# A change to a kernel

A Trainium2 kernel in raw Bass. Each change is traced through the code before it is run; then its result is given, and at the end why.

## The inputs

From the reference program:

~~~python
kernel_name = 'mk_gnn_preln_d2_gnn_r32_e559c8'
~~~

The reference program's inputs, by name, type and shape:

~~~text
x: float32 [512, 1024]
src: int32 [8192]
dst: int32 [8192]
edge_weight: float32 [8192]
L0_gnn_W_hh: float32 [2048, 1024]
L0_gnn_b_hh: float32 [1024]
L0_gnn_W_oo: float32 [2048, 1024]
L0_gnn_b_oo: float32 [1024]
L0_gnn_W_ho: float32 [2048, 1024]
L0_gnn_b_ho: float32 [1024]
L0_gnn_W_a: float32 [1024, 1]
L0_gnn_b_a: float32 [1]
L0_gnn_W_hn: float32 [2048, 1024]
L0_gnn_b_hn: float32 [1024]
L0_gnn_W_on: float32 [2048, 1024]
L0_gnn_b_on: float32 [1024]
L1_gnn_W: float32 [1024, 1024]
L1_gnn_b: float32 [1024]
~~~

## The kernel

This version passes the check below. Parts that the changes do not touch are left out, as marked.

~~~python
from contextlib import ExitStack
import concourse.bass as bass
from concourse import mybir
from concourse.alu_op_type import AluOpType as ALU
ACT = mybir.ActivationFunctionType
AX = mybir.AxisListType
F32, F32R, BF16, F16 = mybir.dt.float32, mybir.dt.float32r, mybir.dt.bfloat16, mybir.dt.float16
F8, U8, I32 = mybir.dt.float8e4, mybir.dt.uint8, mybir.dt.int32
P = 128
EPS = 1e-5
TINY = 1e-30
BIG = float(2 ** 20)
MARK = 64.0
MARK_F8 = 2.0
TILE_HH, TILE_OO = 2, 12
BLOCK_H = 1
def tile_order(T):
    first = 16
    runs = [(0, first, T - first)]
    runs.append((T - first, TILE_OO, first - TILE_OO))
    runs.append((T - TILE_OO, TILE_HH, TILE_OO - TILE_HH))
    runs.append((T - TILE_HH, 0, TILE_HH))
    return runs
class Step:
    def __init__(self, eng, sem):
        self.eng, self.sem, self.n = eng, sem, 0
    def __call__(self, ins):
        self.n += 1
        ins.then_inc(self.sem, 1)
        self.eng.wait_ge(self.sem, self.n)
def build(nc, x, src, dst, edge_w, W_hh, b_hh, W_oo, b_oo, W_ho, b_ho, W_a, b_a, W_hn, b_hn, W_on, b_on,
          W_1, b_1, out):
    N, D = x.shape
    E = src.shape[0]
    B, K, T = N // P, D // P, E // P
    H = D // 2
    CT = 8
    NC = T // CT
    CE = CT * P
    RUNS = tile_order(T)
    TE = T - TILE_HH
    kind_of = lambda i: 0 if i < T - TILE_OO else 1
    kinds = [(W_ho, b_ho), (W_oo, b_oo)]
    UNITS = 2 * len(kinds)
    C_TOP = K * UNITS
    C_HH = C_TOP + 2 * K
# ... lines 47 to 52 stand in the diff
            w, row = kinds[u // 2][0], (u % 2) * D + k * P
        elif C_HH <= c < C_BOT:
            w, row = W_hh, (c - C_HH) * P
        elif c < C_L1:
            bottom = c >= C_BOT
            q, k = (c - (C_BOT if bottom else C_TOP)) // K, c % K
# ... lines 59 to 62 left out
    with ExitStack() as ctx:
        place = [(nc.sbuf_base + 31) // 32 * 32]
        size = {F32: 4, F32R: 4, I32: 4, BF16: 2, F16: 2, U8: 1}
        def sb(name, shape, dt, over=None):
            n = size[dt]
            for d in shape[1:]:
                n *= d
            at = place[0] if over is None else over
            t = nc.alloc_sbuf_tensor_at(name, shape, dt, offset=at)
            if over is None:
                place[0] += (n + 31) // 32 * 32
                assert place[0] <= nc.sbuf_usable_end, (name, place[0])
            return t, at
        def sem(name):
            return ctx.enter_context(nc.semaphore(name))
        banks = ctx.enter_context(nc.psum_tensor("banks", [P, 8 * H], F32))
        bank = [banks[:, i * H:(i + 1) * H] for i in range(8)]
# ... lines 80 to 86 stand in the diff
        out_stage, _ = sb("out_stage", [P, 8, H], F32, over=at)
        w_hi, at = sb("w_hi", [P, 4, D], F32R)
        w_lo, _ = sb("w_lo", [P, 4, D], F32R)
        RING = 4
        pair_size = 2 * (3 + 1) * N * 2
        pick_dst = [sb(f"pick_dst{r}", [P, 2, 3, N], BF16, over=at + r * pair_size)[0] for r in range(RING)]
        pick_src = [sb(f"pick_src{r}", [P, 2, N], BF16, over=at + r * pair_size + 2 * 3 * N * 2)[0]
                    for r in range(RING)]
        member, at = sb("member", [P, B, E], U8)
        hn_hi, _ = sb("hn_hi", [P, B, D], F32R, over=at)
        hn_lo, _ = sb("hn_lo", [P, B, D], F32R, over=at + B * D * 4)
        hf, _ = sb("hf", [P, B, D], F32, over=at + 2 * B * D * 4)
        adjwT, _ = sb("adjwT", [P, B, N], F32, over=at + 3 * B * D * 4)
        ROWS, REPS = 5, 6
        rows, at = sb("rows", [P, ROWS, 2, D], F32)
        dst_rep, _ = sb("dst_rep", [P, REPS, CE], I32, over=at)
        eye, _ = sb("eye", [P, B, N], BF16, over=at + REPS * CE * 4)
        adjT_hi, _ = sb("adjT_hi", [P, B, N], F32R, over=at + ROWS * 2 * D * 4 - 2 * B * N * 4)
        adjT_lo, _ = sb("adjT_lo", [P, B, N], F32R, over=at + ROWS * 2 * D * 4 - B * N * 4)
        h_edge, at = sb("h_edge", [P, 2, TILE_HH, D], F32)
        adj, _ = sb("adj", [P, B, N], F32, over=at)
        wa_rep, _ = sb("wa_rep", [P, D], F32)
        bias, at = sb("bias", [P, 2, D], F32)
        masked, _ = sb("masked", [P, CE], U8)
        lift, at = sb("lift", [P, CE], F32)
        tally, _ = sb("tally", [P, E // 2], U8, over=at)
        ids_row, _ = sb("ids_row", [T, 2, P], I32, over=at)
        ids_rowf, _ = sb("ids_rowf", [T, 3, P], F32, over=at + 2 * P * 4)
        e_part, at_e = sb("e_part", [P, 3, T], F32)
        pair_row, _ = sb("pair_row", [1, 3, T // 2], F32, over=at_e)
        nibble, _ = sb("nibble", [1, T // 8, 4], F32, over=at_e + 3 * T // 2 * 4)
        ident, _ = sb("ident", [P, P], F32)
        node_no, _ = sb("node_no", [P, N], F16)
        zeros, _ = sb("zeros", [P, P], BF16)
        ids_f, _ = sb("ids_f", [P, 3, T], F32)
        ids_i, _ = sb("ids_i", [P, 2, T], I32)
        node_id, _ = sb("node_id", [P, B], F32)
        w_part, _ = sb("w_part", [P, 3, T], F32, over=at_e)
        pair_end, _ = sb("pair_end", [P, T], BF16)
        tile_lo, _ = sb("tile_lo", [T, 2], F32)
        pair_word, _ = sb("pair_word", [1, T // 8], I32)
        w_col, at = sb("w_col", [P, T, 4], BF16)
        part16, _ = sb("part16", [P, T], BF16)
        rest, _ = sb("rest", [P, T], F32, over=at)
        at_w = at
        logit, at = sb("logit", [P, T], F32)
        ex, _ = sb("ex", [P, T], F32, over=at)
        lb, _ = sb("lb", [P, T], F32)
        lifted, _ = sb("lifted", [P, 2, 32], F32)
        liftT, _ = sb("liftT", [P, 2, 32], F32)
        me, _ = sb("me", [P, T], F32, over=at_w + T * 4)
        ba_rep, _ = sb("ba_rep", [P, 1], F32)
        ones_f, _ = sb("ones_f", [P, 1], F32)
        nhalf, _ = sb("nhalf", [P, B], F32)
        stats, _ = sb("stats", [P, B, 2, 6], F32)
        mv, _ = sb("mv", [P, B, 2], F32)
        veps, _ = sb("veps", [P, B], F32)
        rstd, _ = sb("rstd", [P, B], F32)
        count, _ = sb("count", [P, B, 2], F32)
        cmax, _ = sb("cmax", [P, B, NC], F32)
        deg_in, _ = sb("deg_in", [P, B], F32)
        deg_out, _ = sb("deg_out", [P, B], F32)
        wsum, _ = sb("wsum", [P, B], F32)
        w_out, _ = sb("w_out", [P, B], F32)
        f_dst, _ = sb("f_dst", [P, B], F32)
        f_src, _ = sb("f_src", [P, B], F32)
        rden, _ = sb("rden", [P, B], F32)
        mx, _ = sb("mx", [P, B], F32)
        mrest, _ = sb("mrest", [P, B], F32)
        mpart, _ = sb("mpart", [P, B, 3], BF16)
        table = [[nc.dram_tensor(f"table{k}{s}", [N, D], F32, kind="Internal").ap() for s in range(2)]
                 for k in range(3)]
# ... lines 159 to 165 stand in the diff
        bias_in = [sem(f"bias_in{s}") for s in range(2)]
        w_in = [sem(f"w_in{s}") for s in range(SLOTS)]
        stored = [sem(f"stored{s}") for s in range(STAGE)]
        row_in = [sem(f"row_in{s}") for s in range(ROWS)]
        hi_done = sem("hi_done"); lo_done = sem("lo_done"); chunk_used = sem("chunk_used")
        bank_done = sem("bank_done"); evac = sem("evac")
        consts = sem("consts"); own = sem("dve_step"); consts2 = sem("pool_consts_own")
        idsf_ready = sem("idsf_ready"); idsT_ready = sem("idsT_ready"); ids_ready = sem("ids_ready")
        var_ready = sem("var_ready"); rstd_ready = sem("rstd_ready")
        h_pre = sem("h_pre"); h_ready = sem("h_ready"); hT_ready = sem("hT_ready")
        fT_hi_done = sem("fT_hi_done"); fT_lo_done = sem("fT_lo_done")
        member_done = sem("member_done"); count_done = sem("count_done"); edge_done = sem("edge_done")
        lift_ready = sem("lift_ready"); lift_out = sem("lift_out"); lift_in = sem("lift_in"); max_done = sem("max_done")
        pair_ready = sem("pair_ready"); odd_ready = sem("odd_ready"); eye_made = sem("eye_made"); eye_out = sem("eye_out"); src_in = [sem(f"src_in{r}") for r in range(RING)]; own_act = sem("act_step"); adj_done = sem("adj_done"); adj_full = sem("adj_full")
        adj_ready = sem("adj_ready"); adjT_done = sem("adjT_done"); adjwT_ready = sem("adjwT_ready")
        wsum_ready = sem("wsum_ready"); wdeg_ready = sem("wdeg_ready"); fac_ready = sem("fac_ready")
        mpart_ready = sem("mpart_ready"); me_done = sem("me_done"); arg_ready = sem("arg_ready"); ex_ready = sem("ex_ready")
        adjT_hi_done = sem("adjT_hi_done"); adjT_lo_done = sem("adjT_lo_done")
        hn_hi_done = sem("hn_hi_done"); hn_lo_done = sem("hn_lo_done")
        z_done = sem("z_done"); x_again = sem("x_again")
        x2_step = sem("x2_step"); t_ready = sem("t_ready"); out_ready = sem("out_ready")
        out_stored = sem("out_stored")
        TOP, HH, BOT, L1 = UNITS, UNITS + 1, UNITS + 2, UNITS + 3
        first_chunk = {TOP: C_TOP, HH: C_HH, BOT: C_BOT, L1: C_L1}
        done_before = {TOP: 7 * UNITS, HH: 7 * UNITS + 6, BOT: 7 * UNITS + 9, L1: 7 * UNITS + 15}
        def bank_ready(eng, unit, j):
            first, before = first_chunk.get(unit, K * unit), done_before.get(unit, 7 * unit)
            if unit == BOT:
                if j in (1, 7):
                    eng.wait_ge(chunk_used, first + (K if j == 1 else 2 * K))
                else:
                    eng.wait_ge(bank_done, before + max(j, 1))
            elif unit == TOP:
                if j in (1, 7):
                    eng.wait_ge(chunk_used, first + (2 * K if j == 1 else K))
                else:
                    eng.wait_ge(bank_done, before + (j - 1 if j > 1 else 6))
            elif j == (3 if unit == HH else 7):
# ... lines 204 to 228 stand in the diff
                eng.dma_start(lift_row[c, :, a:a + 32], liftT[a:a + CT, c % 2, :]).then_inc(lift_out, 16)
        def fetch_lift(eng, c):
            eng.wait_ge(lift_out, 16 * 4 * (c + 1))
            eng.wait_ge(count_done, 2 * B)
            if c >= 1:
                eng.wait_ge(max_done, B * c)
            eng.dma_start(lift[:, :], lift_row[c].rearrange("t p -> (t p)").partition_broadcast(P)).then_inc(lift_in, 16)
        block = ctx.enter_context(nc.Block())
        AB = ((0, 0), (0, 1), (1, 0))
        fT, wS, hn, adjT = (fT_hi, fT_lo), (w_hi, w_lo), (hn_hi, hn_lo), (adjT_hi, adjT_lo)
        @block.sync
        def _(sp):
            for b in range(B):
                sp.dma_start(xf[:, b, :], x[b * P:(b + 1) * P, :]).then_inc(x_in[b], 16)
            for a, arr in enumerate((src, dst, edge_w)):
                tgt = ids_row[:, a, :] if a < 2 else ids_rowf[:, a, :]
# ... lines 245 to 252 stand in the diff
            LEAD = 7
            for c in range(SLOTS):
                load(c)
            sp.dma_start(wa_rep[:, :], W_a.rearrange("d o -> (d o)").partition_broadcast(P)).then_inc(wa_in, 16)
            sp.dma_start(ba_rep[:, :], b_a.partition_broadcast(P)).then_inc(wa_in, 16)
            load_bias(0, b_ho)
            load_bias(1, b_oo)
            sp.wait_ge(h_ready, B)
            sp.dma_start(h_row.rearrange("(b p) d -> p b d", p=P), xf[:, :, :]).then_inc(h_out, 16)
            for c in range(SLOTS, K + LEAD):
                load(c)
            for u in range(UNITS):
                for j in range(8):
                    e = 8 * u + j
                    sp.wait_ge(evac, e + 1)
                    m, n = j // 2, j % 2
                    sp.dma_start(table[u // 2][u % 2][m * P:(m + 1) * P, n * H:(n + 1) * H],
                                 stage[:, e % STAGE, :]).then_inc(stored[e % STAGE], 16)
# ... lines 271 to 282 stand in the diff
                fetch_lift(sp, c)
            sp.wait_ge(me_done, 1)
            load_bias(5, b_1)
            sp.dma_start(hf[:, :, :], h_row.rearrange("(b p) d -> p b d", p=P)).then_inc(h_back, 16)
            sp.wait_ge(hn_lo_done, B)
            for c in range(C_BOT + SLOTS, C_BOT + K):
                load(c)
            for b in range(B):
                sp.dma_start(hf[:, b, :], x[b * P:(b + 1) * P, :]).then_inc(x_again, 16)
            for c in range(C_BOT + K, C_END):
                load(c)
            for j in range(8):
                m, n = j // 2, j % 2
                sp.wait_ge(out_ready, j + 1)
                sp.dma_start(out[m * P:(m + 1) * P, n * H:(n + 1) * H], out_stage[:, j, :]).then_inc(out_stored, 16)
            sp.wait_ge(out_stored, 16 * 8)
        @block.gpsimd
        def _(pool):
            pool.memset(ident[:, :], 0.0).then_inc(consts2, 1)
            pool.iota(node_no[:, :], [[1, N]], base=0, channel_multiplier=0,
# ... lines 303 to 317 left out
            def fetch(i):
                kind, slot = kind_of(i), i % ROWS
                if i >= ROWS:
                    pool.wait_ge(edge_done, i - ROWS + 1)
                for side in range(2):
                    pool.indirect_dma_start(out=rows[:, slot, side, :], out_offset=None, in_=table[kind][side],
                                            in_offset=bass.IndirectOffsetOnAxis(ap=ids_i[:, side, i:i + 1], axis=0)
# ... lines 325 to 328 left out
            pool.wait_ge(h_out, 16)
            for side in range(2):
                for r in range(TILE_HH):
                    i = TE + r
                    pool.indirect_dma_start(out=h_edge[:, side, r, :], out_offset=None, in_=h_row,
                                            in_offset=bass.IndirectOffsetOnAxis(ap=ids_i[:, side, i:i + 1], axis=0)
                                            ).then_inc(hh_in[side][r], 16)
            def fetch_one_hot(pair, first_pair):
                slot = pair % RING
                if first_pair + pair >= RING:
                    pool.wait_ge(adj_done, first_pair + pair - (RING - 1))
                pool.indirect_dma_start(out=pick_src[slot][:, 0, :], out_offset=None, in_=eye_row,
                                        in_offset=bass.IndirectOffsetOnAxis(ap=ids_i[:, 0, 2 * pair:2 * pair + 1], axis=0)
                                        ).then_inc(src_in[slot], 16)
            tables_stored(0)
            pool.wait_ge(eye_out, 16)
# ... lines 345 to 359 stand in the diff
                fetch_one_hot(pair, T // 2)
            for n in range(B):
                power(2 + n, rstd, veps, var_ready, rstd_ready)
        @block.scalar
        def _(act):
            def dst_rep_load(c):
                i0 = c * CT
                for p0, t0, n in RUNS:
                    a, z = max(i0, p0), min(i0 + CT, p0 + n)
                    if a < z:
                        t = t0 + a - p0
# ... lines 371 to 380 stand in the diff
                act.activation(xf[:, b, :], xf[:, b, :], ACT.Relu).then_inc(h_ready, 1)
            hi(1)
            for f in range(K):
                act.wait_ge(hT_ready, f + 1)
                act.activation(fT_hi[:, f, :], bank[f][:, :], ACT.Copy).then_inc(fT_hi_done, 1)
            hi(2)
            for c in range(REPS):
                dst_rep_load(c)
            hi(3)
            def evacuate(u):
                if u == 0:
                    act.wait_ge(h_out, 16)
                for j in range(8):
# ... lines 394 to 397 left out
                    act.activation(stage[:, e % STAGE, :], bank[j][:, :], ACT.Copy).then_inc(evac, 1)
            def count_nodes(half, b):
                act.wait_ge(member_done, (half + 1) * NC // 2)
                if half or b:
# ... lines 402 to 421 stand in the diff
                if c == 11:
                    for r in range(REPS, NC):
                        act.wait_ge(member_done, r - REPS + 1)
# ... lines 425 to 436 left out
            def pick(pair, tiles, first_pair):
                slot = pair % RING
                if first_pair + pair >= RING:
                    act.wait_ge(adj_done, first_pair + pair - (RING - 1))
                for r in tiles:
                    t = pair * 2 + r
# ... lines 443 to 446 left out
                part = pick_src[slot][:, tiles[0]:2, :]
                act.activation(part, part.bitcast(F16), ACT.Relu, bias=ones_f[:, 0:1], scale=-1.0).then_inc(odd_ready, 1)
            for pair in range(T // 2):
                if pair == 0:
                    act.wait_ge(hh_logits, TILE_HH)
# ... lines 452 to 457 left out
            for s in range(B):
                act.wait_ge(adjT_done, s + 1)
                act.activation(adjwT[:, s, :], bank[4 + s][:, :], ACT.Copy).then_inc(adjwT_ready, 1)
            for pair in range(EARLY, T // 2):
                pick(pair, (1,), T // 2)
                if pair % CT == CT - 1:
                    act.wait_ge(h_back, 16)
                    b = pair // CT
                    act.activation(hn_hi[:, b, :], hf[:, b, :], ACT.Copy).then_inc(hn_hi_done, 1)
            for s in range(B):
                act.wait_ge(adjT_done, B + s + 1)
                act.activation(adjT_hi[:, s, :], bank[4 + s][:, :], ACT.Copy).then_inc(adjT_hi_done, 1)
            for c in range(C_BOT, C_BOT + 4):
                hi(c)
            for f in range(K):
                act.wait_ge(z_done, f + 1)
                act.activation(fT_hi[:, f, :], bank[f][:, :], ACT.Copy).then_inc(fT_hi_done, 1)
            act.wait_ge(adjwT_ready, B)
            for s in range(B):
                act.activation(adjT_hi[:, s, :], adjwT[:, s, :], ACT.Copy).then_inc(adjT_hi_done, 1)
# ... lines 478 to 484 left out
            for f in range(K):
                act.wait_ge(z_done, K + f + 1)
                act.activation(fT_hi[:, f, :], bank[f][:, :], ACT.Copy).then_inc(fT_hi_done, 1)
            for c in range(C_L1 + 4, C_END):
                hi(c)
        @block.vector
        def _(dve):
# ... lines 492 to 499 left out
            def dst_loads(c):
                total = 0
                for cc in range(c % REPS, c + 1, REPS):
                    for p0, t0, n in RUNS:
                        total += max(cc * CT, p0) < min(cc * CT + CT, p0 + n)
                return total
            def norm_stats(blocks, arrived=None):
                for b in blocks:
                    if arrived is not None:
                        dve.wait_ge(arrived[b], 16)
                    for n in range(2):
                        ins = dve.bn_stats(stats[:, b, n, :], xf[:, b, n * H:(n + 1) * H])
                    step(ins)
# ... lines 513 to 522 stand in the diff
            lo(0)
            dve.wait_ge(rstd_ready, 1)
            for b in range(B):
                dve.tensor_scalar(xf[:, b, :], xf[:, b, :], mv[:, b, 0:1], rstd[:, b:b + 1], ALU.subtract,
# ... lines 527 to 532 left out
            for b in range(2, B):
                step(dve.scalar_tensor_tensor(block_no, ids_rowf[:, 1, :], float(b * P), block_no, ALU.is_ge, ALU.add))
# ... lines 535 to 539 left out
            for k, op in enumerate((ALU.min, ALU.max)):
# ... lines 541 to 545 left out
            step(dve.scalar_tensor_tensor(pair_row[:, 2, :], pair_row[:, 1, :], 4.0, pair_row[:, 0, :], ALU.mult, ALU.add))
# ... lines 547 to 562 left out
            def edge(i):
                r = i % ROWS
                dve.wait_ge(row_in[r], (i // ROWS + 1) * 32)
                step(dve.tensor_tensor(rows[:, r, 0, :], rows[:, r, 0, :], rows[:, r, 1, :], ALU.add))
                dve.scalar_tensor_tensor(rows[:, r, 0, :], rows[:, r, 0, :], 0.0, wa_rep[:, :], ALU.max, ALU.mult,
                                         accum_out=logit[:, i:i + 1]).then_inc(edge_done, 1)
            def lift_chunk(c):
                a, z = c * CT, (c + 1) * CT
                dve.wait_ge(edge_done, min(z, TE))
                if c == NC - 1:
                    dve.wait_ge(hh_logits, TILE_HH)
                step(dve.tensor_scalar(lb[:, a:z], logit[:, a:z], ba_rep[:, 0:1], None, ALU.add))
                step(dve.tensor_scalar(lifted[:, c % 2, 0:CT], lb[:, a:z], BIG, None, ALU.add))
                if c >= 2:
                    dve.wait_ge(lift_out, 16 * 4 * (c - 1))
                dve.transpose(liftT[:, c % 2, :], lifted[:, c % 2, :]).then_inc(lift_ready, 1)
            def chunk_max(c):
                dve.wait_ge(lift_in, 16 * (c + 1))
                for b in range(B):
                    if c or b:
                        dve.wait_ge(max_done, B * c + b)
                    dve.tensor_tensor_reduce(masked[:, :], lift[:, :], member[:, b, c * CE:(c + 1) * CE], 1.0 / MARK, 0.0,
                                             ALU.mult, ALU.max, cmax[:, b, c:c + 1]).then_inc(max_done, 1)
            def evacuate(u):
                kind = u // 2
                dve.wait_ge(bias_in[kind % 2], 16 * (kind // 2 + 1))
                for j in range(8):
# ... lines 590 to 593 left out
                    dve.tensor_tensor(stage[:, e % STAGE, :], bank[j][:, :], bias[:, kind % 2, n * H:(n + 1) * H],
                                      ALU.add).then_inc(evac, 1)
            for c in range(1, 4):
                lo(c)
# ... lines 598 to 600 left out
            split3(w_part, ids_f[:, 2, :], T)
            dve.memset(w_col[:, :, 0:1], 1.0)
            step(dve.tensor_copy(w_col[:, :, 1:4], w_part.rearrange("p k t -> p t k")))
            step(dve.memset(lifted[:, :, :], 0.0))
            dve.wait_ge(words_ready, 1)
            dve.wait_ge(wa_in, 32)
            def keep_top(banks):
                for j in banks:
                    m, n = j // 2, j % 2
# ... lines 610 to 626 stand in the diff
                for i in range(done, EDGES_BY[c]):
                    edge(i)
                done = max(done, EDGES_BY[c])
                if c == 19:
# ... lines 631 to 636 stand in the diff
                    dve.wait_ge(bias_in[1], 32)
                    dve.wait_ge(bias_in[0], 32)
                    for s in range(STAGE):
                        dve.wait_ge(stored[s], 16 * UNITS)
# ... lines 641 to 649 stand in the diff
                    chunk_max(maxes[c])
            dve.wait_ge(bias_in[0], 48)
            for r in range(TILE_HH):
                for n in range(2):
                    bank_ready(dve, HH, 2 * r + n)
                    ins = dve.tensor_tensor(h_edge[:, 0, r, n * H:(n + 1) * H], bank[2 * r + n][:, :],
                                            bias[:, 0, n * H:(n + 1) * H], ALU.add)
                step(ins)
                dve.scalar_tensor_tensor(h_edge[:, 0, r, :], h_edge[:, 0, r, :], 0.0, wa_rep[:, :], ALU.max, ALU.mult,
                                         accum_out=logit[:, TE + r:TE + r + 1]).then_inc(hh_logits, 1)
            def spread(word, pair, parts, first_pair):
                k, slot = pair % 4, pair % RING
                if first_pair + pair >= RING:
                    dve.wait_ge(adj_done, first_pair + pair - (RING - 1))
                lo_b, hi_b = dve.snap((word >> (4 * k)) & 3), dve.snap((word >> (4 * k + 2)) & 3)
                with dve.Fori(lo_b, hi_b + 1) as b:
                    for r in range(2):
                        t = pair * 2 + r
                        dve.scalar_tensor_tensor(pick_dst[slot][:, r, :, bass.ds(b * P, P)],
                                                 node_no[:, None, bass.ds(b * P, P)].broadcast_to([P, 3, P]),
                                                 ids_f[:, 1, t:t + 1], parts[:, :, t:t + 1].broadcast_to([P, 3, P]),
# ... lines 671 to 686 stand in the diff
            for k in range(3):
                ins = dve.tensor_copy(mpart[:, :, k], left[:, :])
                if k == 2:
                    ins.then_inc(mpart_ready, 1)
                else:
                    step(ins)
                    step(dve.tensor_tensor(mrest[:, :], left[:, :], mpart[:, :, k], ALU.subtract))
                    left = mrest
            dve.wait_ge(adj_full, 1)
            for b in range(B):
                ins = dve.tensor_reduce(wsum[:, b:b + 1], bank[b][:, :], AX.X, ALU.add)
# ... lines 698 to 704 left out
            step(dve.tensor_reduce(mrest[:, :], sums[:, :, 1:4], AX.X, ALU.add))
# ... lines 706 to 713 left out
            dve.tensor_tensor(me[:, :], rest[:, :], lb[:, :], ALU.subtract).then_inc(arg_ready, 1)
# ... lines 715 to 731 left out
            def low_of(dst_t, s, psum, hi_t, hi_sem, hi_n, done):
                dve.wait_ge(hi_sem, hi_n)
                dve.tensor_tensor(dst_t[:, s, :], psum, hi_t[:, s, :].bitcast(F32), ALU.subtract).then_inc(done, 1)
# ... lines 735 to 746 left out
            def second_x(m):
                for n in range(2):
# ... lines 749 to 751 left out
                    dve.scalar_tensor_tensor(xf[:, m, a:z], xf[:, m, a:z], 0.0, hf[:, m, a:z], ALU.max,
                                             ALU.add).then_inc(x2_step, 1)
                dve.wait_ge(x2_step, 2 * m + 2)
                norm_stats((m,))
            def root(m):
                dve.tensor_scalar(veps[:, :], mv[:, :, 1], EPS, None, ALU.add).then_inc(var_ready, 1)
# ... lines 758 to 762 left out
            def second_h_lo(m):
                dve.wait_ge(hn_hi_done, B + m + 1)
                dve.scalar_tensor_tensor(hn_lo[:, m, :], hf[:, m, :], 0.0, hn_hi[:, m, :].bitcast(F32), ALU.max,
                                         ALU.subtract).then_inc(hn_lo_done, 1)
# ... lines 767 to 784 left out
            for j in range(8):
                m, n = j // 2, j % 2
                a, z = n * H, (n + 1) * H
                bank_ready(dve, L1, j)
                step(dve.tensor_tensor(out_stage[:, j, :], bank[j][:, :], bias[:, 1, a:z], ALU.add))
                dve.scalar_tensor_tensor(out_stage[:, j, :], out_stage[:, j, :], 0.0, xf[:, m, a:z], ALU.max,
                                         ALU.add).then_inc(out_ready, 1)
        @block.tensor
        def _(pe):
# ... lines 794 to 805 left out
                        ins.then_inc(hT_ready, 1)
            pe.wait_ge(words_ready, 1)
            pe.wait_ge(ids_ready, 1)
            for b in range(B):
# ... lines 810 to 816 stand in the diff
                    if k == 0 and evac_wait is not None:
                        pe.wait_ge(evac, evac_wait + (j + 1))
                    m, n = j // 2, j % 2
                    for p, (a, b) in enumerate(AB):
                        ins = pe.matmul(bank[j][:, :], fT[a][:, k, m * P:(m + 1) * P],
                                        wS[b][:, slot, n * H:(n + 1) * H],
                                        start=(k == 0 and p == 0), stop=(k == K - 1 and p == 2))
                    if k == K - 1 and j != banks[-1]:
                        ins.then_inc(bank_done, 1)
                ins.then_inc(chunk_used, 1)
            ALL = range(8)
            for k in range(K):
                chunk(k, k, k % 4, ALL, None, first=True)
# ... lines 830 to 839 stand in the diff
                for g in range(K // 2):
# ... lines 841 to 847 stand in the diff
                            ins = pe.transpose(bank[4 + g][:, (2 * i + r) * P:(2 * i + r + 1) * P],
                                               h_edge[:, side, r, f * P:(f + 1) * P], ident[:, :])
                    ins.then_inc(hhT_ready, 1)
            transpose_edges(0)
            pe.wait_ge(evac, 8 * UNITS + 8)
# ... lines 853 to 867 stand in the diff
            def adj_clear():
                for b in range(B):
                    pe.matmul(bank[b][:, :], zeros[:, :], node_no[:, :], start=True, stop=True)
                pe.matmul(bank[4][:, 0:4 * B], zeros[:, :], node_no[:, 0:4 * B], start=True, stop=True)
# ... lines 872 to 879 left out
            def adj_sum(first_pair, deg):
                for pair in range(T // 2):
                    k, slot = pair % 4, pair % RING
                    word = words[pair // 4]
                    lo, hi = pe.snap((word >> (4 * k)) & 3), pe.snap((word >> (4 * k + 2)) & 3)
                    pe.wait_ge(pair_ready, first_pair + pair + 1)
                    pe.wait_ge(odd_ready, first_pair + pair + 1)
                    pe.wait_ge(src_in[slot], 16 * ((first_pair + pair) // RING + 1))
                    if deg:
                        for r in range(2):
                            for b in range(B):
                                pe.matmul(bank[4][:, 4 * b:4 * b + 4], pick_src[slot][:, r, b * P:(b + 1) * P],
                                          w_col[:, 2 * pair + r, :], start=False, stop=True, skip_group_check=True)
                    with pe.Fori(lo, hi + 1) as b:
                        for r in range(2):
                            for p in range(3):
                                pe.matmul(banks[:, bass.ds(b * H, H)], pick_dst[slot][:, r, p, bass.ds(b * P, P)],
# ... lines 897 to 899 left out
            def transpose_adj(n):
                for b in range(B):
                    pe.wait_ge(adj_ready, n + b + 1)
                for s in range(B):
                    for b in range(B):
                        ins = pe.transpose(bank[4 + s][:, b * P:(b + 1) * P], adj[:, b, s * P:(s + 1) * P], ident[:, :])
# ... lines 906 to 912 stand in the diff
            pe.wait_ge(mpart_ready, 1)
            for t in range(T):
                for b in range(B):
# ... lines 916 to 926 left out
            def features(order, n_adj, n_hn, first_layer):
                for i, s in enumerate(order):
                    pe.wait_ge(adjT_lo_done, n_adj + (s + 1 if i == 0 or n_adj == 0 else B))
                    pe.wait_ge(hn_lo_done, n_hn + i + 1)
                    for f in range(K):
# ... lines 932 to 935 left out
                        for p, (a, b) in enumerate(AB):
# ... lines 937 to 940 left out
            def products(c0, blocks):
                banks = range(2 * blocks[0], 2 * blocks[-1] + 2)
                for k in range(K // 2):
                    chunk(c0 + k, k, k % 4, banks, None)
# ... lines 945 to 951 stand in the diff
                                                wS[b][:, k % 4, n * H:(n + 1) * H],
                                                start=False, stop=(k == K - 1 and p == 2))
                            if k == K - 1 and 2 * m + n != banks[-1]:
                                ins.then_inc(bank_done, 1)
                        if m == blocks[-1]:
                            ins.then_inc(chunk_used, 1)
            features(range(B), 0, 0, True)
            pe.wait_ge(fT_lo_done, 2 * K)
            for k in range(K):
                chunk(C_BOT + k, k, k % 4, range(2), None)
            products(C_BOT + K, range(BLOCK_H, B))
# ... lines 963 to 984 left out
~~~

## The check

Each version is built for the chip and then run in the instruction-level simulator with its race detector on. The run must end, and the outputs must be finite and agree with the reference within bounds. A version can fail by a data race, a semaphore race, a deadlock, NaN or inf, wrong values, a read of memory that it has not written, or a refusal by the build. The simulator fills memory that was never written with NaN and refuses most reads of bytes that still belong to an earlier tile.

## Change 1, to the kernel above

~~~diff
--- before.py
+++ after.py
@@ -47,6 +47,11 @@
     C_BOT = C_HH + 2 * K
     C_L1 = C_BOT + 2 * K
     C_END = C_L1 + K
+    RAW = range(C_TOP, C_BOT)
+    def split_no(c):
+        return c if c < C_TOP else c - len(RAW)
+    def chunk_of(n):
+        return n if n < C_TOP else n + len(RAW)
     def chunk_rows(c):
         if c < C_TOP:
             u, k = c // K, c % K
@@ -80,7 +85,8 @@
         xf, at = sb("xf", [P, B, D], F32)
         STAGE = 8
         stage, _ = sb("stage", [P, STAGE, H], F32, over=at)
-        fT_hi, _ = sb("fT_hi", [P, K, N], F32R)
+        fT_hi, at = sb("fT_hi", [P, K, N], F32R)
+        fT_raw, _ = sb("fT_raw", [P, K, N], F32, over=at)
         fT_lo, _ = sb("fT_lo", [P, K, N], F32R)
         SLOTS = 4
         w_raw, at = sb("w_raw", [P, SLOTS, D], F32)
@@ -159,7 +165,7 @@
         eye_row = nc.dram_tensor("eye_row", [N, N], BF16, kind="Internal").ap()
         h_row = nc.dram_tensor("h_row", [N, D], F32, kind="Internal").ap()
         lift_row = nc.dram_tensor("lift_row", [NC, CT, P], F32, kind="Internal").ap()
-        h_out = sem("h_out"); hh_in = [[sem(f"hh_in{side}{r}") for r in range(TILE_HH)] for side in range(2)]; hhT_ready = sem("hhT_ready"); hh_hi_done = sem("hh_hi_done"); hh_lo_done = sem("hh_lo_done"); hh_logits = sem("hh_logits"); h_back = sem("h_back")
+        h_out = sem("h_out"); hh_in = [[sem(f"hh_in{side}{r}") for r in range(TILE_HH)] for side in range(2)]; hhT_ready = sem("hhT_ready"); hh_raw_done = sem("hh_raw_done"); fT_raw_done = sem("fT_raw_done"); hh_logits = sem("hh_logits"); h_back = sem("h_back")
         words_ready = sem("words_ready"); x_in = [sem(f"x_in{b}") for b in range(B)]
         ids_in = sem("ids_in"); wa_in = sem("wa_in")
         dst_in = [sem(f"dst_in{s}") for s in range(REPS)]
@@ -204,25 +210,27 @@
                 eng.wait_ge(chunk_used, first + (2 * K if unit == HH else K))
             else:
                 eng.wait_ge(bank_done, before + j + 1)
-        MIX = 48
         EDGES_BY = [0] * C_BOT
         for c in range(20, C_BOT):
             if c < 28:
                 n = 2 * (c - 19)
+            elif c < 32:
+                n = 16 + c - 27
             elif c < 36:
-                n = 16 + min(2 * (c - 27), 13 + (c - 34))
-            elif c < C_HH:
-                n = 30 + min(c - 35, 10)
+                n = 20 + 2 * (c - 31)
+            elif c < 44:
+                n = 28 + 13 * (c - 35) // 8
+            elif c < 52:
+                n = 41 + 5 * (c - 43) // 8
             else:
-                n = min(40 + (c - C_HH + 1) // 2, MIX)
+                n = 46 + 16 * (c - 51) // 12
             EDGES_BY[c] = n
-        LIFT_AFTER = (24, 28, 33, 38, 46, C_HH + 15)
-        SEND_AFTER = (26, 30, 34, 40, 47, C_HH + 15)
-        FETCH_AFTER = (27, 31, 36, 42, C_HH, C_HH + 15)
-        MAX_AFTER = (29, 34, 38, 45, C_HH + 8)
-        def pairs_after(i):
-            return range(2 * i, 2 * i + 2) if i < TE - MIX - 1 else range(2 * i, T // 2)
-        SP_LIFT = 6
+        LIFT_AFTER = (24, 28, 33, 38, 43, 53, 59)
+        SEND_AFTER = (25, 29, 34, 39, 44, 54, 60)
+        FETCH_AFTER = (26, 30, 35, 40, 45, 55, 61)
+        MAX_AFTER = (27, 32, 37, 42, 47, 57)
+        LAST_MAX = 8
+        SP_LIFT = 7
         def send_lift(eng, c):
             eng.wait_ge(lift_ready, c + 1)
             for a in range(0, P, 32):
@@ -245,8 +253,10 @@
                 for i0, t0, n in RUNS:
                     sp.dma_start(tgt[i0:i0 + n], arr[t0 * P:(t0 + n) * P].rearrange("(t p) -> t p", p=P)).then_inc(ids_in, 16)
             def load(c):
-                if c >= SLOTS:
-                    sp.wait_ge(lo_done, c - SLOTS + 1)
+                if c - SLOTS in RAW:
+                    sp.wait_ge(chunk_used, c - SLOTS + 1)
+                elif c >= SLOTS:
+                    sp.wait_ge(lo_done, split_no(c - SLOTS) + 1)
                 sp.dma_start(w_raw[:, c % SLOTS, :], chunk_rows(c)).then_inc(w_in[c % SLOTS], 16)
             def load_bias(n, vec):
                 sp.dma_start(bias[:, n % 2, :], vec.partition_broadcast(P)).then_inc(bias_in[n % 2], 16)
@@ -271,12 +281,13 @@
                 if u % 2 == 1:
                     load_bias(2 + u // 2, (b_hn, b_on)[u // 2])
                 for c in range(K * (u + 1) + LEAD, K * (u + 2) + LEAD):
-                    load(c)
-            for c in range(C_TOP + LEAD + K, C_HH + LEAD):
+                    if c < C_TOP + SLOTS:
+                        load(c)
+            for c in range(C_TOP + SLOTS, C_HH + SLOTS):
                 load(c)
             sp.wait_ge(evac, 8 * UNITS + 8)
             load_bias(4, b_hh)
-            for c in range(C_HH + LEAD, C_BOT + SLOTS):
+            for c in range(C_HH + SLOTS, C_BOT + SLOTS):
                 load(c)
             for c in range(SP_LIFT, NC):
                 send_lift(sp, c)
@@ -345,15 +356,10 @@
             for i in range(TE):
                 if i and kind_of(i) != kind_of(i - 1):
                     tables_stored(kind_of(i))
-                if i == MIX + ROWS:
-                    pool.wait_ge(hh_logits, TILE_HH)
-                    for pair in range(RING):
-                        fetch_one_hot(pair, 0)
                 fetch(i)
-                if i >= MIX + ROWS:
-                    first = 2 * (i - MIX - ROWS) + RING
-                    for pair in range(first, first + 2 if i < TE - 1 else T // 2):
-                        fetch_one_hot(pair, 0)
+            pool.wait_ge(hh_logits, TILE_HH)
+            for pair in range(T // 2):
+                fetch_one_hot(pair, 0)
             power(1, f_dst, wsum, wsum_ready, fac_ready)
             power(1, f_src, w_out, wdeg_ready, fac_ready)
             for pair in range(T // 2):
@@ -371,10 +377,11 @@
                         act.dma_start(dst_rep[:, c % REPS, (a - i0) * P:(z - i0) * P],
                                       dst[t * P:(t + z - a) * P].partition_broadcast(P)).then_inc(dst_in[c % REPS], 16)
             def hi(c):
+                n = split_no(c)
                 act.wait_ge(w_in[c % SLOTS], 16 * (c // SLOTS + 1))
-                if c >= 4:
-                    act.wait_ge(chunk_used, c - 3)
-                act.activation(w_hi[:, c % 4, :], w_raw[:, c % SLOTS, :], ACT.Copy).then_inc(hi_done, 1)
+                if n >= 4:
+                    act.wait_ge(chunk_used, chunk_of(n - 4) + 1)
+                act.activation(w_hi[:, n % 4, :], w_raw[:, c % SLOTS, :], ACT.Copy).then_inc(hi_done, 1)
             hi(0)
             for b in range(B):
                 act.wait_ge(h_pre, b + 1)
@@ -402,20 +409,21 @@
                     act.wait_ge(count_done, half * B + b)
                 act.activation(tally[:, :], member[:, b, half * (E // 2):(half + 1) * (E // 2)], ACT.Copy,
                                accum_out=count[:, b, half:half + 1]).then_inc(count_done, 1)
-            def high_of_edges(side):
+            def keep_edges(side):
                 for g in range(K // 2):
                     act.wait_ge(hhT_ready, side * (K // 2) + g + 1)
-                    act.activation(fT_hi[:, 2 * g:2 * g + 2, side * 2 * P:(side + 1) * 2 * P],
-                                   bank[4 + g].rearrange("p (f e) -> p f e", f=2), ACT.Copy).then_inc(hh_hi_done, 1)
+                    act.activation(fT_raw[:, 2 * g:2 * g + 2, side * 2 * P:(side + 1) * 2 * P],
+                                   bank[4 + g].rearrange("p (f e) -> p f e", f=2), ACT.Copy).then_inc(hh_raw_done, 1)
             sends = {after: c for c, after in enumerate(SEND_AFTER)}
             fetches = {after: c for c, after in enumerate(FETCH_AFTER)}
             for c in range(4, C_BOT):
                 if c == C_HH + 4:
                     act.wait_ge(chunk_used, C_HH)
-                    high_of_edges(0)
+                    keep_edges(0)
                 if c == C_HH + 8:
-                    high_of_edges(1)
-                hi(c)
+                    keep_edges(1)
+                if c not in RAW:
+                    hi(c)
                 if c == 5:
                     act.wait_ge(eye_made, 1)
                     act.dma_start(eye_row.rearrange("(b p) n -> p b n", p=P), eye[:, :, :]).then_inc(eye_out, 16)
@@ -513,10 +521,11 @@
                     ins = dve.bn_aggr(mv[:, b, :], stats[:, b, :, :])
                     step(ins)
             def lo(c):
-                dve.wait_ge(hi_done, c + 1)
-                if c >= 4:
-                    dve.wait_ge(chunk_used, c - 3)
-                dve.tensor_tensor(w_lo[:, c % 4, :], w_raw[:, c % SLOTS, :], w_hi[:, c % 4, :].bitcast(F32), ALU.subtract
+                n = split_no(c)
+                dve.wait_ge(hi_done, n + 1)
+                if n >= 4:
+                    dve.wait_ge(chunk_used, chunk_of(n - 4) + 1)
+                dve.tensor_tensor(w_lo[:, n % 4, :], w_raw[:, c % SLOTS, :], w_hi[:, n % 4, :].bitcast(F32), ALU.subtract
                                   ).then_inc(lo_done, 1)
             norm_stats(range(B), x_in)
             dve.tensor_scalar(veps[:, :], mv[:, :, 1], EPS, None, ALU.add).then_inc(var_ready, 1)
@@ -610,17 +619,12 @@
                     bank_ready(dve, TOP, j)
                     dve.tensor_tensor(xf[:, m, n * H:(n + 1) * H], bank[j][:, :],
                                       bias[:, 0 if m < BLOCK_H else 1, n * H:(n + 1) * H], ALU.add).then_inc(evac, 1)
-            def low_of_edges(side):
-                for g in range(K // 2):
-                    dve.wait_ge(hh_hi_done, side * (K // 2) + g + 1)
-                    part = (slice(None), slice(2 * g, 2 * g + 2), slice(side * 2 * P, (side + 1) * 2 * P))
-                    dve.tensor_tensor(fT_lo[part], bank[4 + g].rearrange("p (f e) -> p f e", f=2),
-                                      fT_hi[part].bitcast(F32), ALU.subtract).then_inc(hh_lo_done, 1)
             lifts = {after: c for c, after in enumerate(LIFT_AFTER)}
             maxes = {after: c for c, after in enumerate(MAX_AFTER)}
             done = 0
             for c in range(4, C_BOT):
-                lo(c)
+                if c not in RAW:
+                    lo(c)
                 if c < 20:
                     for part in (2 * (c - 4), 2 * (c - 4) + 1):
                         build_member(part // B, part % B)
@@ -631,6 +635,9 @@
                     evacuate(1)
                 if c == 35:
                     evacuate(3)
+                    for k in range(0, K, 2):
+                        dve.tensor_tensor(fT_raw[:, k:k + 2, :], fT_hi[:, k:k + 2, :].bitcast(F32),
+                                          fT_lo[:, k:k + 2, :].bitcast(F32), ALU.add).then_inc(fT_raw_done, 1)
                     dve.wait_ge(count_done, 2 * B)
                     step(dve.tensor_reduce(deg_in[:, :], count[:, :, :], AX.X, ALU.add))
                 if c == C_TOP + 11:
@@ -641,9 +648,6 @@
                     keep_top(range(2, 8))
                 if c == C_HH + 3:
                     keep_top(range(2))
-                    low_of_edges(0)
-                if c == C_HH + 7:
-                    low_of_edges(1)
                 if c in lifts:
                     lift_chunk(lifts[c])
                 if c in maxes:
@@ -671,16 +675,12 @@
                                                  ALU.is_equal, ALU.mult)
                 dve.memset(pair_end[:, first_pair + pair:first_pair + pair + 1], 0.0).then_inc(pair_ready, 1)
             words = [dve.value_load(pair_word[0:1, q:q + 1], min_val=0, max_val=16 ** 4 - 1) for q in range(T // 8)]
-            chunk_max(5)
-            for t in range(MIX, TE):
-                edge(t)
-                if t % CT == CT - 1 or t == TE - 1:
-                    lift_chunk(t // CT)
-                for pair in pairs_after(t - MIX):
-                    spread(words[pair // 4], pair, w_part, 0)
-                if t == TE - 2:
-                    chunk_max(6)
-            chunk_max(7)
+            lift_chunk(NC - 1)
+            chunk_max(NC - 2)
+            for pair in range(T // 2):
+                spread(words[pair // 4], pair, w_part, 0)
+                if pair == LAST_MAX:
+                    chunk_max(NC - 1)
             dve.wait_ge(max_done, B * NC)
             step(dve.tensor_reduce(mx[:, :], cmax[:, :, :], AX.X, ALU.max))
             left = mx
@@ -810,7 +810,7 @@
                 ins = pe.transpose(bank[K - 1][:, b * P:(b + 1) * P], xf[:, b, (K - 1) * P:K * P], ident[:, :])
             ins.then_inc(hT_ready, 1)
             def chunk(c, k, slot, banks, evac_wait, first=False):
-                pe.wait_ge(lo_done, c + 1)
+                pe.wait_ge(lo_done, split_no(c) + 1)
                 for j in banks:
                     if first and k == 0:
                         pe.wait_ge(fT_lo_done, j + 1)
@@ -830,10 +830,22 @@
             with pe.Fori(1, UNITS) as u:
                 for k in range(K):
                     chunk(u * K + k, k, k % 4, ALL, u * 8 - 8)
+            def raw_chunk(c, k, banks):
+                pe.wait_ge(w_in[c % SLOTS], 16 * (c // SLOTS + 1))
+                for j in banks:
+                    if k == 0:
+                        pe.wait_ge(evac, 8 * UNITS - 8 + j + 1)
+                    m, n = j // 2, j % 2
+                    ins = pe.matmul(bank[j][:, :], fT_raw[:, k, m * P:(m + 1) * P], w_raw[:, c % SLOTS, n * H:(n + 1) * H],
+                                    start=(k == 0), stop=(k == K - 1))
+                    if k == K - 1 and j != banks[-1]:
+                        ins.then_inc(bank_done, 1)
+                ins.then_inc(chunk_used, 1)
             for k in range(K):
-                chunk(C_TOP + k, k, k % 4, range(2, 8), 8 * UNITS - 8)
+                pe.wait_ge(fT_raw_done, k // 2 + 1)
+                raw_chunk(C_TOP + k, k, range(2, 8))
             for k in range(K):
-                chunk(C_TOP + K + k, k, k % 4, range(2), 8 * UNITS - 8)
+                raw_chunk(C_TOP + K + k, k, range(2))
             def transpose_edges(side):
                 for r in range(TILE_HH):
                     pe.wait_ge(hh_in[side][r], 16)
@@ -841,7 +853,7 @@
                     if side == 0:
                         pe.wait_ge(evac, 8 * UNITS + g + 3)
                     else:
-                        pe.wait_ge(hh_lo_done, g + 1)
+                        pe.wait_ge(hh_raw_done, g + 1)
                     for i in range(2):
                         for r in range(TILE_HH):
                             f = 2 * g + i
@@ -853,15 +865,13 @@
             for k in range(2 * K):
                 if k == K - 2:
                     transpose_edges(1)
-                side = k // K
-                pe.wait_ge(hh_lo_done, side * (K // 2) + (k % K) // 2 + 1)
-                pe.wait_ge(lo_done, C_HH + k + 1)
+                side, c = k // K, C_HH + k
+                pe.wait_ge(hh_raw_done, side * (K // 2) + (k % K) // 2 + 1)
+                pe.wait_ge(w_in[c % SLOTS], 16 * (c // SLOTS + 1))
                 for j in range(2 * TILE_HH):
                     r, n = j // 2, j % 2
-                    for p, (a, b) in enumerate(AB):
-                        ins = pe.matmul(bank[j][:, :], fT[a][:, k % K, (2 * side + r) * P:(2 * side + r + 1) * P],
-                                        wS[b][:, k % 4, n * H:(n + 1) * H],
-                                        start=(k == 0 and p == 0), stop=(k == 2 * K - 1 and p == 2))
+                    ins = pe.matmul(bank[j][:, :], fT_raw[:, k % K, (2 * side + r) * P:(2 * side + r + 1) * P],
+                                    w_raw[:, c % SLOTS, n * H:(n + 1) * H], start=(k == 0), stop=(k == 2 * K - 1))
                     if k == 2 * K - 1 and j < 2 * TILE_HH - 1:
                         ins.then_inc(bank_done, 1)
                 ins.then_inc(chunk_used, 1)
@@ -906,7 +916,7 @@
                     ins.then_inc(adjT_done, 1)
             words = [pe.value_load(pair_word[0:1, q:q + 1], min_val=0, max_val=16 ** 4 - 1) for q in range(T // 8)]
             pe.wait_ge(hh_logits, TILE_HH)
-            pe.wait_ge(hh_lo_done, K)
+            pe.wait_ge(hh_raw_done, K)
             adj_clear()
             adj_sum(0, True)
             adj_close(True)
@@ -945,7 +955,7 @@
                 for m in blocks:
                     for k in range(K // 2, K):
                         if m == blocks[0]:
-                            pe.wait_ge(lo_done, c0 + k + 1)
+                            pe.wait_ge(lo_done, split_no(c0 + k) + 1)
                         for n in range(2):
                             for p, (a, b) in enumerate(AB):
                                 ins = pe.matmul(bank[2 * m + n][:, :], fT[a][:, k, m * P:(m + 1) * P],
~~~

### Trace

1. Hunks in order, with the constants first: 8 banks of H and `m = j // 2` give N=512, B=4, D=1024, K=8, H=512. The constants fit T=64, TE=62, NC=8, UNITS=4, C_TOP=32, C_HH=48, C_BOT=64, C_L1=80, C_END=88.
   - `RAW` = 32..63, with `split_no` and `chunk_of` renumbering the split chunks.
   - `fT_raw` is F32 over `fT_hi`.
   - `hh_hi_done`/`hh_lo_done` become `hh_raw_done`/`fT_raw_done`.
   - `EDGES_BY` and the LIFT/SEND/FETCH/MAX tables change; `SP_LIFT` is 7.
   - SP `load` waits and ranges change.
   - Pool one-hot fetches move after all edge fetches.
   - ACT `hi` is renumbered, and `keep_edges` writes `fT_raw`.
   - DVE `lo` is renumbered, `fT_raw` is summed at c=35, `low_of_edges` is removed, and the tail is reordered.
   - PE gains `raw_chunk`, the HH loop reads raw operands, and the `lo_done` waits are renumbered.

2. `fT_raw`: who writes it before PE reads it? At c=35 DVE runs `evacuate(3)`, whose last bank waits `chunk_used` 32, so every PE read of `fT_hi` and `fT_lo` in units 0..3 is over. Then four `tensor_tensor` adds write `fT_raw[:, k:k+2, :]` over the same addresses as input 0, element onto itself. PE waits `fT_raw_done, k // 2 + 1`, reaching 4 at k=6 and 7. The values are hi+lo, the original features. The alias adds no bytes, and the next over-layout uses the `at` that `w_raw, at` sets again. Closed.

3. Is the raw matmul legal and well counted? Both operands are F32 in SBUF, with a 128-column stationary operand and a 512-column moving operand into one bank. `start` falls on k=0 and `stop` on k=7. `bank_done` gets 5 increments from banks 2..6, then 1 from bank 0, total 6, which is what `done_before[HH]` = 7·4+6 expects. Evacuation waits are 25+j, as `evac_wait + (j + 1)` gave. Closed.

4. Weight slots. `load(35)` waits `lo_done` 32 (chunk 31 split). `load(36)` waits `chunk_used` 33, and `load(67)` waits 64. `load(68)` has c-4=64, not RAW, and waits `lo_done` 33. PE waits `w_in[c % 4]` at 16·(c//4+1), and the next load into that slot follows PE's use. The SP ranges cover 31..35 in u=2, nothing in u=3, then 36..51 and 52..67: each chunk is loaded once. Closed by `if c < C_TOP + SLOTS`.

5. Split ring. `hi(64)` has n=32, waits `chunk_used` 29, and writes `w_hi` slot 0. These bytes also hold `pick_dst`/`pick_src`. Does the weak wait let them be overwritten early? ACT has first passed `adjT_done, B + s + 1`, after both adjacency sums on PE. `hi(68)` waits `chunk_of(32)+1` = 65. `hi_done` and `lo_done` continue at 33. Closed.

6. `split_no(c)` inside `pe.Fori(1, UNITS)` receives `u * K + k`, a runtime value, and evaluates `c < C_TOP` in Python. If such a comparison counts as true, c is returned, correct for 8..31. Whether the builder accepts it cannot be settled from the lines; it remains a risk outside the verdict.

7. Edge features. ACT at c=52 waits `chunk_used` 48, so TOP reads of `fT_raw` are finished. `keep_edges(0)` writes columns 0..255 from banks 4..7; side 1 writes 256..511. PE's second transposes wait `hh_raw_done` g+1, so ACT has read bank 4+g. HH k=0 waits 1; k=15 waits 8. HH writes banks 0..3 while ACT reads 4..7. Closed.

8. `EDGES_BY` against the lifts. c=24: 10≥8; 28: 17≥16; 33: 24≥24; 38: 32≥32; 43: 41≥40; 53: 48≥48; 59: 56≥56; 63: 62. Edges run before lifts in an iteration, so no wait on `edge_done` is unsatisfied. The maxima at 27, 32, 37, 42, 47 and 57 follow the fetches at 26, 30, 35, 40, 45 and 55. `fetch(0)` at c=26 also needs `count_done` 8, which ACT itself raises; the lines that place `count_nodes` are left out.

9. `lift_out` is one semaphore for every send, 64 per chunk. Can a later send meet an earlier wait? For chunks 0..6 ACT sends c, then fetches c, which waits `16 * 4 * (c + 1)`, before it sends c+1: 25, 26, 29, 30, ..., 60, 61. Within ACT this is ordered.

10. Now the handover to SP at chunk 7. ACT sends 6 at c=60 and at c=61 waits `lift_out` 448. SP `send_lift(7)` starts once `lift_ready` is 8, from DVE `lift_chunk(7)`. In the tail DVE runs `lift_chunk(NC - 1)` first and `chunk_max(NC - 2)` second. `lift_chunk(7)` waits `edge_done` 62, `hh_logits` 2 and `lift_out` `16 * 4 * (c - 1)` = 384, which covers sends 0..5 only. Nothing here waits for 448.

11. Does another chain order send 7 after ACT's wait for 448? SP's earlier waits end at `chunk_used` 64. PE's HH needs ACT only up to `keep_edges(1)` at c=56, before c=60. DVE's edges need the Pool fetches, which pace on `edge_done`. DVE's `chunk_max(5)` at 57 proves `lift_in` 96, hence send 5. `chunk_max(6)` would prove `lift_in` 112 and thus the 448 wait, but it stands after the lift. No chain is found.

12. The old order tests this reading. There the handover was at chunk 6, and `chunk_max(5)` ran before the edges that led to `lift_chunk(6)`. It waited `lift_in` 96, so ACT's fetch 5 and its wait for 384 came first. Old `chunk_max(6)` at t=60 likewise preceded `lift_chunk(7)` at t=61. The new tail drops that order.

13. Consequence: send 6 (ACT queue) and send 7 (SP queue) may both be incrementing `lift_out` while ACT waits for 448, and chunk 7's increments can fill chunk 6's count. The Trainium skill's DMA page warns of this: two DMAs in flight on one semaphore let a wait pass before the first has landed. In the likely timing send 6 lands during the last edges, so the values may still be right; the order is what is missing.

14. Remaining places. `lift_in`: SP's fetch 7 waits `max_done` 28, after `chunk_max(6)`, so it is ordered. `LAST_MAX` 8: spreading pair 8 needs `adj_done` 5, and PE and ACT can supply that while SP fetches 7; no cycle. Pool's one-hot writes still follow `hh_logits`, after the last use of the split weights they overlay.

15. The one fault that the printed lines establish is the unordered pair of sends on `lift_out`, against ACT's wait for 448 in fetch 6. It depends on order, not on values, so a detector that works from ordering should report it before any output is compared. The symbolic comparison and the unseen `count_nodes` placement are lesser doubts. The forecast is a semaphore race.

Verdict before the run: it fails with a semaphore race (chance of passing: 21 in 100).

### Result

The version failed with a semaphore race.

~~~text
SemaphoreRace: SP (I-352) increments semaphore 164:lift_out from 448 to 464 and is not ordered after Activation (I-1438)'s wait for it >= 448, which can be met by Activation (I-1432) (incremented it to 400), Activation (I-1433) (incremented it to 416), Activation (I-1434) (incremented it to 432), Activation (I-1435) (incremented it to 448) and also by Activation (I-1433) (incremented it to 416), Activation (I-1434) (incremented it to 432), Activation (I-1435) (incremented it to 448) and this update: on hardware the wait may pass after either.
~~~

## Trying a fix

Steps 10 to 13 found it: SP's I-352 is the first increment of send 7, 448 to 464, unordered after Activation's I-1438, fetch 6's wait for 448. The tail's `lift_chunk(NC - 1)` releases it too early; `chunk_max(NC - 2)` must come first, restoring the old order.

~~~diff
--- before.py
+++ after.py
@@ -676,6 +676,6 @@
                 dve.memset(pair_end[:, first_pair + pair:first_pair + pair + 1], 0.0).then_inc(pair_ready, 1)
             words = [dve.value_load(pair_word[0:1, q:q + 1], min_val=0, max_val=16 ** 4 - 1) for q in range(T // 8)]
+            chunk_max(NC - 2)
             lift_chunk(NC - 1)
-            chunk_max(NC - 2)
             for pair in range(T // 2):
                 spread(words[pair // 4], pair, w_part, 0)
~~~

`chunk_max(6)` waits `lift_in` 112, which needs fetch 6, issued after Activation's wait for 448. `lift_ready` 8, and so send 7, now follows that wait. No cycle appears: fetch 6 needs only send 6 and `max_done` 24, both available before the tail. Counts and space stay unchanged. The remaining risk is a second fault hidden by the first, in the raw operands' overlays or in left-out lines; no printed line shows one. Chance of passing: 85 in 100.

The patched version passed the check.

The run confirms that the exchange passes the check; the patched version was not run on a chip. It cures the fault. It gives up one overlap: chunk 7's lift and send no longer run beside the wait for chunk 6's fetch and the maxima on it. The forecast's "needs only send 6 and `max_done` 24" is false: `fetch_lift` also waits `eng.wait_ge(count_done, 2 * B)`, which is met long before.

## Why change 1 failed

A count that increments from two queues can reach, in a wait that does not count the later send, proves the earlier send complete only if the later one is ordered after the wait, or after the increments that the wait counted. The message reports SP's increment as not ordered after the wait, and lists it among those that could meet the count. The Trainium skill's DMA page reports stale reads on trn2 from two in-flight DMAs sharing a semaphore. Before the change `chunk_max(5)` protected the handover. A chip could be harmed: fetch 6 could read part of `lift_row[6]` before it lands and spoil the maxima; not run.

The trace in hindsight. The forecast before the first run was right. Steps 10 and 11 decided it, and step 12 correctly names the lost order. Recounted: edges 10, 17, 24, 32, 41, 48, 56 against lifts of 8 to 56; `bank_done` 5 + 1 = 6; `load(68)` waits `lo_done` 33; pair 8 waits `adj_done` 5.

Step 6 left open `c < C_TOP` on a loop value, and step 8 the placement of `count_nodes`, which rests on left-out lines. The patched version keeps both, so the result settles them for the check.

To carry over. When a change moves which queue sends a chunk, or reorders the consumer around it, check, for each wait on the shared DMA semaphore that does not count the new queue's sends, that those sends are ordered after the wait or after the increments that the wait counted. Otherwise restore one of these orders or give those sends their own semaphore.
